# A change to a kernel

A Trainium2 kernel in raw Bass. Each change is traced through the code before it is run; then its result is given, and at the end why.

## The inputs

From the reference program:

~~~python
kernel_name = 'mk_adaln_d2_jaxref_r8_3ce3ea'
~~~

The reference program's inputs, by name, type and shape:

~~~text
L0_attn_x: float32 [16, 256, 128]
L0_attn_Wq: float32 [128, 128]
L0_attn_bq: float32 [128]
L0_attn_Wk: float32 [128, 128]
L0_attn_bk: float32 [128]
L0_attn_Wv: float32 [128, 128]
L0_attn_bv: float32 [128]
L0_attn_Wpos: float32 [128, 128]
L0_attn_Wout: float32 [128, 128]
L0_attn_bout: float32 [128]
L0_attn_u_bias: float32 [16, 8]
L0_attn_v_bias: float32 [16, 8]
L0_attn_ln_gamma: float32 [128]
L0_attn_ln_beta: float32 [128]
L0_ffn_router_w: float32 [8, 128]
L0_ffn_w_gate: float32 [8, 256, 128]
L0_ffn_w_up: float32 [8, 256, 128]
L0_ffn_w_down: float32 [8, 128, 256]
L0_c: float32 [16, 128]
L0_wmod: float32 [128, 768]
L1_attn_wq: float32 [128, 128]
L1_attn_bq: float32 [128]
L1_attn_wk: float32 [128, 128]
L1_attn_bk: float32 [128]
L1_attn_wv: float32 [128, 128]
L1_attn_bv: float32 [128]
L1_attn_wo: float32 [128, 128]
L1_attn_bo: float32 [128]
L1_ffn_w_gate: float32 [352, 128]
L1_ffn_w_up: float32 [352, 128]
L1_ffn_w_down: float32 [128, 352]
L1_c: float32 [16, 128]
L1_wmod: float32 [128, 768]
~~~

## The kernel

This version passes the check below. Parts that the changes do not touch are left out, as marked.

~~~python
from contextlib import ExitStack
import numpy as np
import concourse.bass as bass
from concourse import mybir
F32 = mybir.dt.float32
F16 = mybir.dt.float16
I32 = mybir.dt.int32
ALU = mybir.AluOpType
ACT = mybir.ActivationFunctionType
AX_X = mybir.AxisListType.X
B, T, D = 16, 256, 128
H, DH = 16, 8
N = B * T
NT = N // 128
PAIRS = NT // 2
IL = 128 // B
HID, E = 256, 8
FF = 352
NPOS = 2 * T - 1
ND = D + H
SCALE = float(DH) ** -0.5
C_POS, C_BD, C_ID, C_TOT = 0, 512, 640, 768
# ... lines 23 to 38 left out
class Chain:
    def __init__(self, eng, sem):
        self.eng, self.sem, self.n, self.base = eng, sem, 0, 0
    def __call__(self, ins):
        self.n += 1
        ins.then_inc(self.sem, 1)
        self.eng.wait_ge(self.sem, self.base + self.n)
def adaln_program(nc, a, out):
    consts = nc.inline_tensor(shape_constants(), name="shape_constants").ap()
# ... lines 48 to 52 left out
    pos_d = nc.dram_tensor("positions_split", [H, 3, DH, 512], F16, kind="Internal").ap()
# ... lines 54 to 58 left out
    def sem(name):
        return outer.enter_context(nc.semaphore(name))
    with outer:
        R1 = sb("R1", [128, N], F32, outer)
        R2 = sb("R2", [128, NT, D], F32, outer)
        CON = sb("CON", [128, C_TOT], F32, outer)
        MOD = [sb(f"MOD{l}", [128, 6, D], F32, outer) for l in range(2)]
# ... lines 66 to 68 left out
        LN = sb("LN", [128, 6, NT], F32, outer)
        PS = outer.enter_context(nc.psum_tensor("PS", [128, 8, 512], F32))
        XX = sb("XX", [128, 4 * N], F16, outer)
        YY = sb("YY", [128, 4 * N], F16, outer)
        RN = sb("RN", [E, 128], F32, outer)
        RT2 = sb("RT2", [128, 2, E], F16, outer)
        banks = [PS[:, i, :] for i in range(8)]
        XP, XC = ([XX[:, (2 * i + j) * N:(2 * i + j + 1) * N] for j in range(2)] for i in range(2))
        YP, YC = ([YY[:, (2 * i + j) * N:(2 * i + j + 1) * N] for j in range(2)] for i in range(2))
        WGN, WUN, WDN = (YY[:, N * i:N * i + N].bitcast(F32).rearrange("p (k d) -> p k d", k=16) for i in range(3))
# ... lines 79 to 87 left out
        COL = sb("COL", [128, 8], F32, at)
        CTR = sb("CTR", [128, 2, 128], F32, at)
        BVR = sb("BVR", [128, 128], F32, at)
        BOUT = sb("BOUT", [128, 128], F32, at)
        WQT, WKT, WPT, WVT, WOT = (sb(n, [128, 128], F32, at) for n in ("WQT", "WKT", "WPT", "WVT", "WOT"))
# ... lines 93 to 96 left out
        TM = [sb(f"TM{j}", [128, 288], F16, at) for j in range(2)]
# ... lines 98 to 102 left out
        P = [REG[:, 4096 * j:4096 * j + 4096] for j in range(2)]
# ... lines 104 to 109 left out
        WMOD = [P[1][:, 512 + 6 * D * l:512 + 6 * D * (l + 1)] for l in range(2)]
        WN = P[1][:, 512 + 12 * D:512 + 17 * D].rearrange("p (w d) -> p w d", w=5)
        HN = P[0].rearrange("p (n d) -> p n d", n=NT)
# ... lines 113 to 135 left out
        VN = sb("VN", [128, B, 2, 130], F32, l1)
        EX = [sb(f"EX{j}", [128, 512], F32, l1) for j in range(2)]
        RL = [sb(f"RL{j}", [128, 512], F32, l1) for j in range(2)]
        KVM = sb("KVM", [128, B, ND], F32, l1)
# ... lines 140 to 143 left out
        HN3 = sb("HN3", [128, NT, D], F32, ff)
        XQ = sb("XQ", [128, NT, D], F32, ff)
        QS = [t.bitcast(F32) for t in (XX[:, 0:2 * N], XX[:, 2 * N:4 * N])]
        AM = [sb(f"AM{j}", [128, NT * 8], F32, ff) for j in range(3)]
# ... lines 148 to 152 left out
        XT = [sb(f"XT{j}", [128, 2, 128], F32, ff) for j in range(2)]
        HT = sb("HT", [128, 2, 3, 128], F32, ff)
        YB = [sb(f"YB{j}", [128, 2, 128], F32, ff) for j in range(2)]
        pair_buffers = [[QS[j][:, 2 * FF * v:2 * FF * (v + 1)].rearrange("p (k s) -> p k s", s=16) for j in range(2)]
# ... lines 157 to 163 stand in the diff
        loop_per = [0]
        pre_ready, gap_ready, l_kkm, f_xt, f_q = (sem(s) for s in ("pre_ready", "gap_ready", "l_kkm", "f_xt", "f_q"))
        pe_prep, prep_done = sem("pe_prep"), sem("prep_done")
        h_ready, t_done, t_evac = sem("h_ready"), sem("t_done"), sem("t_evac")
        var_ready, rstd_ready = sem("var_ready"), sem("rstd_ready")
        proj, high_done, stage, v_mm, v_done = (sem(s) for s in ("proj", "high_done", "stage", "v_mm", "v_done"))
        zeroed = sem("zeroed")
        x_in = [sem(f"x_in{p}") for p in range(2)]
        y_in = [sem(f"y_in{p}") for p in range(2)]
        max_mm, max_done, neg_ready = (sem(s) for s in ("max_mm", "max_done", "neg_ready"))
        neg_in = [sem(f"neg_in{i}") for i in range(2)]
        st_mm, exp_done, pv_mm, ev_done = (sem(s) for s in ("st_mm", "exp_done", "pv_mm", "ev_done"))
        den_out, den_in, rec_ready, rec_out, rec_in, norm_done, num_out = (sem(s) for s in (
            "den_out", "den_in", "rec_ready", "rec_out", "rec_in", "norm_done", "num_out"))
        t_den_out, t_den_in, t_rec_out, t_rec_in, t_norm, t_num_out = (sem(s) for s in (
            "t_den_out", "t_den_in", "t_rec_out", "t_rec_in", "t_norm", "t_num_out"))
        o_in, o_mm, o_add = sem("o_in"), sem("o_mm"), sem("o_add")
        ld_moe, ld_l1, ld_ff = (sem(s) for s in ("ld_moe", "ld_l1", "ld_ff"))
        m_tr, m_ev, lg_mm, cmb = sem("m_tr"), sem("m_ev"), sem("lg_mm"), sem("cmb")
        gu_mm, sg_done, h_done, y_mm, acc_done = (sem(s) for s in ("gu_mm", "sg_done", "h_done", "y_mm", "acc_done"))
        l_q, l_ex, l_qd, l_kv, l_kvd, l_kk, l_kkd = (sem(s) for s in (
            "l_q", "l_ex", "l_qd", "l_kv", "l_kvd", "l_kk", "l_kkd"))
        l_nd, l_ndd, l_o, l_od = (sem(s) for s in ("l_nd", "l_ndd", "l_o", "l_od"))
        f_w, f_tr, f_ev, f_gu, f_sg, f_h, f_ht, f_hv, f_y, f_out = (sem(s) for s in (
            "f_w", "f_tr", "f_ev", "f_gu", "f_sg", "f_h", "f_ht", "f_hv", "f_y", "f_out"))
        f_ye, f_yg, x_round = sem("f_ye"), sem("f_yg"), sem("x_round")
        stored = sem("stored")
        block = outer.enter_context(nc.Block())
# ... lines 192 to 198 stand in the diff
        def key_row(b):
# ... lines 200 to 218 stand in the diff
                p = h % 2
                src = pos_d[h]
                window = bass.AP(src.tensor, src.offset, [[64, 4], [512, 3 * DH], [1, 319]])
                sp.dma_start(TB[p][0:96, 0:319], window).then_inc(x_in[p], 16)
            def maximum_positions(h):
                p = h % 2
                src = pos_d[h, 0]
                window = bass.AP(src.tensor, src.offset, [[32, 8], [512, DH], [1, 287]])
                sp.dma_start(TM[p][0:64, 0:287], window).then_inc(y_in[p], 16)
# ... lines 228 to 230 left out
            def maximum_keys(h):
                sp.dma_start(KM[h % 2][:, :], khi_d[DH * h:DH * h + DH, :].rearrange("d (n j) -> n d j", n=B))\
                    .then_inc(y_in[h % 2], 16)
            def maximum_queries(h, src):
                for s in range(8):
                    sp.dma_start(YP[h % 2][8 * (7 - s):8 * (7 - s) + 8, :].rearrange("p (b s a) -> p s b a", b=B, s=8)[:, s],
                                 src.rearrange("p (b s a) -> p s b a", b=B, s=8)[:, s]).then_inc(y_in[h % 2], 16)
            def first_position_queries(h):
                p, rows = h % 2, slice(DH * h, DH * h + DH)
                for j in range(4):
                    cols = slice(1024 * (3 - j), 1024 * (3 - j) + 1024)
                    for k, part in enumerate(PARTS):
                        to = 24 * j + 8 * k
                        sp.dma_start(XP[p][to:to + 8, cols], NAT[NAT_QV + part][rows, cols]).then_inc(x_in[p], 16)
            def first_content_queries(h):
                p, rows = h % 2, slice(DH * h, DH * h + DH)
                for w in range(4):
                    for k, part in enumerate(PARTS):
                        to = 24 * w + 8 * k
                        sp.dma_start(XC[p][to:to + 8, :].rearrange("p (c w i) -> p w c i", c=4, w=4)[:, w],
                                     NAT[NAT_QU + part][rows, :].rearrange("p (c w i) -> p w c i", c=4, w=4)[:, w]).then_inc(x_in[p], 16)
            def score_queries(h):
                p = h % 2
                both, high = qv_d[h].rearrange("k d x -> (k d) x"), qv_d[h, 0]
                for j in range(4):
                    cols = slice(1024 * (3 - j), 1024 * (3 - j) + 1024)
                    sp.dma_start(XP[p][24 * j:24 * j + 16, cols], both[:, cols]).then_inc(x_in[p], 16)
                    sp.dma_start(XP[p][24 * j + 16:24 * j + 24, cols], high[:, cols]).then_inc(x_in[p], 16)
                both, high = (t.rearrange("p (c w i) -> p w c i", c=4, w=4)
                              for t in (qu_d[h].rearrange("k d x -> (k d) x"), qu_d[h, 0]))
                xc = XC[p][:, :].rearrange("p (c w i) -> p w c i", c=4, w=4)
                for w in range(4):
                    sp.dma_start(xc[24 * w:24 * w + 16, w], both[:, w]).then_inc(x_in[p], 16)
                    sp.dma_start(xc[24 * w + 16:24 * w + 24, w], high[:, w]).then_inc(x_in[p], 16)
            sp.wait_ge(prep_done, 4)
# ... lines 266 to 278 stand in the diff
                                 NAT[NAT_K + part][DH * h:DH * h + DH, :].rearrange("p (w x) -> p w x", w=4)).then_inc(k_first, 16)
            sp.wait_ge(khi_first, 16)
            for h in range(2):
                maximum_keys(h)
            sp.wait_ge(high_done, 16)
            maximum_queries(0, NQB[0:DH, :])
            sp.wait_ge(stage, 16)
# ... lines 286 to 288 left out
            sp.wait_ge(stage, 24)
# ... lines 290 to 342 left out
            sp.wait_ge(zeroed, 14)
            for k, w in enumerate(("gate", "up")):
                src = a["L1_ffn_w_" + w]
                at0 = 384 * k
                sp.dma_start(FN[:, at0:at0 + 256].rearrange("p (c d) -> p c d", c=2),
                             src[0:256, :].rearrange("(c p) d -> p c d", p=128)).then_inc(ld_ff, 16)
                sp.dma_start(FN[0:96, at0 + 256:at0 + 384], src[256:FF, :]).then_inc(ld_ff, 16)
            sp.dma_start(FN[:, 768:768 + FF], a["L1_ffn_w_down"]).then_inc(ld_ff, 16)
            with sp.Fori(0, NT // 4) as c:
                sp.wait_ge(f_out, 2 * c + 2)
                for l in range(IL):
                    sp.dma_start(out_tok[l][:, bass.ds(4 * c, 4), :],
                                 R2[B * l:B * (l + 1), bass.ds(4 * c, 4), :]).then_inc(stored, 16)
# ... lines 356 to 380 stand in the diff
                gp.tensor_tensor(bias, bias, gate, ALU.mult).then_inc(bias_done, 1)
                gp.wait_ge(bias_done, done)
                for c in range(8):
                    t = x[:, 4 * c:4 * c + 4, :]
                    last = gp.tensor_tensor(t, t, bias.unsqueeze(1).to_broadcast([128, 4, D]), ALU.add)
                last.then_inc(bias_done, 1)
                gp.wait_ge(bias_done, done + 1)
            def residual(products, x, tmp, done):
                for c in range(8):
# ... lines 390 to 406 stand in the diff
            gp.wait_ge(stage, 24)
            for part in range(2):
                gp.dma_start(qv_d[1:H, part], NAT[NAT_QV + part][DH:128, :]).then_inc(qv_out, 16)
# ... lines 410 to 415 stand in the diff
                gp.wait_ge(den_out, 16 * (h + 1))
                gp.dma_start(RC[h % 2][:, :], den_d[h % 2].rearrange("(p x) -> p x", p=128)).then_inc(den_in, 16)
            def normalise(h):
                p = h % 2
# ... lines 420 to 426 left out
                gp.tensor_tensor(EV[p], EV[p], RB[p], ALU.mult).then_inc(norm_done, 1)
                gp.wait_ge(norm_done, h + 1)
                for g in range(4):
                    gp.dma_start(R1[DH * h:DH * h + DH, :].rearrange("p (c g x) -> p c g x", c=4, g=4)[:, :, g],
# ... lines 431 to 434 left out
            residual(o_mul, R2, TMP, o_add)
# ... lines 436 to 447 left out
            gp.memset(FN[:, :], 0.0).then_inc(zeroed, 1)
# ... lines 449 to 451 left out
            for c in range(4):
                k = slice(BLOCKS * c, BLOCKS * (c + 1))
                gp.wait_ge(x_round, c + 1)
                gp.tensor_tensor(XQ[:, :, :].rearrange("p n (k s) -> p (n k) s", s=16)[:, k],
                                 QS[0][:, :].rearrange("p (k s) -> p k s", s=16)[:, k],
                                 AM[2][:, k].unsqueeze(2).to_broadcast([128, BLOCKS, 16]), ALU.mult).then_inc(h_ready, 2)
            def output(m, v):
# ... lines 459 to 462 left out
                x = R2[:, bass.ds(2 * m, 2), :]
                gp.tensor_tensor(x, x, YB[v][:, :, :], ALU.add).then_inc(f_out, 1)
            def scale_hidden(m, v):
                gp.wait_ge(f_round, m + 1)
                q = HQ[v][:, :, :].rearrange("p u (k s) -> p (u k) s", s=16)
                gp.tensor_tensor(q, pair_buffers[v][0],
                                 pair_buffers[v][4].unsqueeze(2).to_broadcast([128, 2 * FF // 16, 16]), ALU.mult).then_inc(f_q, 1)
            gp.sem_inc(f_q, 1)
# ... lines 471 to 478 left out
        @block.scalar
        def _(act):
            A = nc.scalar.activation
# ... lines 482 to 503 stand in the diff
                    A(NQB[:, :].rearrange("p (b i) -> p b i", b=B)[:, :, 32 * chunk:32 * chunk + 32],
# ... lines 505 to 510 stand in the diff
                act.dma_start(row[:, half], NEG[half][:, :]).then_inc(neg_in[half], 16)
            def content_rows(h, src, batches):
# ... lines 513 to 519 stand in the diff
            shift_row(0, 0)
            shift_row(0, 1)
            for h in range(H):
                for u in range(8):
# ... lines 524 to 532 left out
                    A(P[jt][:, 1024 * up:1024 * up + 1024].rearrange("p (k x) -> p k x", k=2), ST[u % 2], ACT.Exp).then_inc(exp_done, 1)
# ... lines 534 to 543 left out
            for c in range(12):
# ... lines 545 to 547 left out
                A(W2[w][:, 0, k4, :], t, ACT.Copy, scale=WS).then_inc(m_ev, 1)
            act.wait_ge(m_tr, 13)
            A(RT2[:, 0, :], banks[4][:, 0:E], ACT.Copy, scale=WS).then_inc(m_ev, 1)
            act.wait_ge(num_out, 64 * (H - 1))
            act.wait_ge(t_num_out, 64)
            for c in range(8):
                if c >= 2:
                    act.wait_ge(o_mm, c - 1)
                A(OB[c % 2].rearrange("p (q a b) -> p q a b", q=4, a=8), NUM[:, c % 2::2, c // 2], ACT.Copy).then_inc(o_in, 1)
            centre(3, R2, HN1, centred)
            for c in range(8):
                act.wait_ge(t_done, 8 + c + 1)
                cols = slice(512 * c, 512 * c + 512)
                A(XH[:, 0, cols], banks[4 + c % 2][:, :], ACT.Copy)
                A(R1[:, cols], banks[4 + c % 2][:, :], ACT.Copy).then_inc(t_evac, 1)
            act.wait_ge(gap_ready, 1)
            A(M1[2][:, :, :], M1[2][:, :, :], ACT.Exp).then_inc(cmb, 1)
            def high_hidden(tc, k):
                act.wait_ge(hb_done, 16 * tc + k + 3)
                act.wait_ge(y_mm, 8 * tc + k // 2 + 1)
                A(HH[k % 4][:, 0, :], HB[k % 2][:, :], ACT.Copy).then_inc(hi_done, 1)
            with act.Fori(0, 8) as tc:
                for k in range(16):
                    act.wait_ge(gu_mm, 16 * tc + k + 1)
                    act.wait_ge(hb_done, 16 * tc + k + 1)
                    A(SG[k % 2][:, :], banks[k % 2][:, :], ACT.Silu, scale=1.0 / WS).then_inc(sg_done, 1)
# ... lines 574 to 577 left out
            for c in range(8):
                act.wait_ge(t_done, 16 + c + 1)
                A(R1[:, 512 * c:512 * c + 512], banks[4 + c % 2][:, :], ACT.Copy).then_inc(t_evac, 1)
            act.wait_ge(ld_l1, 128)
            for c in range(8):
# ... lines 583 to 585 left out
                A(EX[c % 2][:, :], banks[c % 2][:, :], ACT.Exp, bias=BQ1[:, 0:1]).then_inc(l_ex, 1)
            for c in range(16):
# ... lines 588 to 591 left out
                A(EX[c % 2][:, 0:256].rearrange("p (j d) -> p j d", j=2), KN[:, c, :, :], ACT.Exp).then_inc(l_ex, 1)
            for c in range(8):
                act.wait_ge(l_tr, c + 1)
                A(R1_bi[:, 2 * c:2 * c + 2, :], banks[6 + c % 2].rearrange("p (b i) -> p b i", b=2), ACT.Copy).then_inc(l_ev, 1)
            centre(5, R2, HN3, centred)
            def evacuate_x(chunks):
                for c in chunks:
                    act.wait_ge(t_done, 24 + c + 1)
                    A(R1[:, 512 * c:512 * c + 512], banks[4 + c % 2][:, :], ACT.Copy).then_inc(t_evac, 1)
            evacuate_x(range(6))
            def stationary(m, v):
                A(XT[v][:, :, :], R1[:, bass.ds(256 * m, 256)].rearrange("p (u t) -> p u t", u=2), ACT.Copy).then_inc(f_xt, 1)
            def evacuate_output(m, v):
# ... lines 605 to 607 left out
                A(YB[v][:, :, :], PS[:, 6:8, 0:128], ACT.Copy).then_inc(f_ye, 1)
            def silu_gate(m):
                act.wait_ge(f_gu, m + 1)
                A(SGP[:, :, :], gate_up[:, :, 0], ACT.Silu).then_inc(f_sg, 1)
            def evacuate_hidden(m):
# ... lines 613 to 616 left out
                A(HT[0:96, :, 2, :], t[0:96, :, 2], ACT.Copy).then_inc(f_hv, 1)
            act.sem_inc(f_hv, 1)
            act.sem_inc(f_ye, 1)
            act.wait_ge(t_evac, 30)
# ... lines 621 to 624 left out
            act.wait_ge(t_evac, 32)
# ... lines 626 to 644 left out
                if m + 3 < PAIRS:
                    stationary(m + 3, (m + 1) % 2)
                evacuate_output(m, m % 2)
        @block.tensor
# ... lines 649 to 669 stand in the diff
                    if c >= 2:
                        pe.wait_ge(t_evac, 8 * k + c - 1)
# ... lines 672 to 680 stand in the diff
                mm(bank, (WKT, WQT, WQT)[kind][:, :],
# ... lines 682 to 687 stand in the diff
                    pe.wait_ge(v_done, c - 1)
                for j in range(4):
                    b, jt = 2 * c + j // 2, j % 2
                    last = mm(banks[6 + c % 2][:, 128 * j:128 * j + 128],
                              R1_bi[:, b, 128 * jt:128 * jt + 128], WVT[:, :], start=True, stop=True)
                last.then_inc(v_mm, 1)
            pe.wait_ge(stage, 24)
            pe.wait_ge(v_done, 8)
            def maximum_scores(h, kk):
# ... lines 697 to 701 left out
                yp = YP[p][:, :].rearrange("p (m a) -> p a m", a=32)
                yc = YC[p][:, :].rearrange("p (m a) -> p a m", a=32)
                for half in range(2):
                    a = 2 * kk + half
                    o = banks[4 + kk % 2][:, T * half:T * half + T]
                    mm(o, yp[:, a], TM[p][:, 31 - a:31 - a + T], start=True, stop=False)
# ... lines 708 to 762 left out
            for c in range(12):
                if c >= 2:
                    pe.wait_ge(w_low, c - 1)
                src = (WGN, WUN, WDN)[c // 4]
# ... lines 767 to 780 left out
            pe.wait_ge(t_evac, 16)
# ... lines 782 to 808 left out
            pe.sem_inc(y_mm, 2)
# ... lines 810 to 823 left out
            pe.wait_ge(t_evac, 24)
            pe.wait_ge(ld_l1, 128)
            for c in range(8):
                if c >= 2:
                    pe.wait_ge(l_qd, c - 1)
                mm(banks[c % 2], L1W[:, 0, :], R1[:, 512 * c:512 * c + 512], start=True, stop=True).then_inc(l_q, 1)
# ... lines 830 to 889 left out
            pe.sem_inc(f_y, 1)
            pe.sem_inc(f_ht, 1)
# ... lines 892 to 899 left out
            def hidden_and_down(m, v):
# ... lines 901 to 909 left out
                for u in range(2):
                    for c in range(3):
                        k = (128, 128, 96)[c]
                        last = mm(banks[6 + u][:, 0:128], HT[0:k, u, c, :], WD1[0:k, c, :], start=(c == 0), stop=(c == 2))
# ... lines 914 to 916 left out
            pe.wait_ge(t_evac, 32)
# ... lines 918 to 923 left out
            hidden_and_down(PAIRS - 1, 1)
        @block.vector
        def _(ve):
            TT, TS, STT = nc.vector.tensor_tensor, nc.vector.tensor_scalar, nc.vector.scalar_tensor_tensor
# ... lines 928 to 935 stand in the diff
                me, mo = STAT[:, tiles, 1], STAT[:, tiles, 4]
                mean, var, t = LN[:, 0, tiles], LN[:, 1, tiles], LN[:, 4, tiles]
                TT(t, me, mo, ALU.subtract)
                TT(mean, me, mo, ALU.add)
                step(TT(var, STAT[:, tiles, 2], STAT[:, tiles, 5], ALU.add))
                TS(mean, mean, -0.5, None, ALU.mult)
                step(TT(t, t, t, ALU.mult))
                step(TS(t, t, 0.25, 1e-5, ALU.mult, ALU.add))
                STT(var, var, 1.0 / D, t, ALU.mult, ALU.add).then_inc(var_ready, 1)
            def scaled(order, dst, scale):
                for c in range(8):
# ... lines 947 to 990 stand in the diff
            for c in range(24):
                kind, chunk, bank = projection(c)
                cols = slice(512 * chunk, 512 * chunk + 512)
# ... lines 994 to 999 stand in the diff
                TT(VB[:, 2 * c:2 * c + 2, :, :, 0:DH], banks[6 + c % 2].rearrange("p (b j h e) -> p b j h e", b=2, j=2, e=DH),
                   BVR[:, :].rearrange("p (h e) -> p h e", e=DH).unsqueeze(1).unsqueeze(1).to_broadcast([128, 2, 2, H, DH]),
                   ALU.add).then_inc(v_done, 1)
# ... lines 1003 to 1007 left out
            def negate(h, half):
                ve.wait_ge(max_done, 16 * h + 8 * half + 8)
                if h:
                    ve.wait_ge(neg_in[half], 16 * h)
                TS(NEG[half][:, :], MX[h % 2][:, 16 * half:16 * half + 16], -1.0, None, ALU.mult).then_inc(neg_ready, 1)
# ... lines 1013 to 1040 left out
            def weights_low(chunks):
                for c in chunks:
# ... lines 1043 to 1045 left out
                    STT(W2[w][:, 1, k4, :], t, WS, W2[w][:, 0, k4, :], ALU.mult, ALU.subtract).then_inc(w_low, 1)
# ... lines 1047 to 1053 left out
            TT(EV[p_end], EV[p_end], RB[p_end], ALU.mult).then_inc(t_norm, 1)
            weights_low(range(8, 12))
            ve.wait_ge(m_ev, 13)
            STT(RT2[:, 1, :], banks[4][:, 0:E], WS, RT2[:, 0, :], ALU.mult, ALU.subtract).then_inc(w_low, 1)
            def gate_projection(c, bank, gate, tmp, product, added):
                if c >= 2:
                    ve.wait_ge(added, c - 1)
                TT(tmp.rearrange("p (n d) -> p n d", n=4), bank.rearrange("p (n d) -> p n d", n=4),
                   gate.unsqueeze(1).to_broadcast([128, 4, D]), ALU.mult).then_inc(product, 1)
            for c in range(8):
                ve.wait_ge(o_mm, c + 1)
# ... lines 1065 to 1071 stand in the diff
                ve.wait_ge(t_evac, 8 + c + 1)
                cols = slice(512 * c, 512 * c + 512)
                TT(XH[:, 1, cols], R1[:, cols], XH[:, 0, cols], ALU.subtract).then_inc(x_high, 1)
            ve.wait_ge(pool, E)
            ve.wait_ge(lg_mm, 1)
            lg = banks[6].rearrange("p (n s e) -> p s n e", s=2, e=E)
            step(TS(LG[0][:, :, :], lg[:, 0], 1.0 / WS, None, ALU.mult))
            step(STT(LG[0][:, :, :], lg[:, 1], 1.0 / WS, LG[0][:, :, :], ALU.mult, ALU.add))
            def best(src, onehot, top, rank):
                step(nc.vector.tensor_reduce(top[:, :, 0], src[:, :, :], AX_X, ALU.max))
                step(TT(onehot[:, :, :], src[:, :, :], top[:, :, :].to_broadcast(wide), ALU.is_ge))
                step(TT(LG[2][:, :, :], onehot[:, :, :], RANK[:, :, :], ALU.mult))
                step(nc.vector.tensor_reduce(rank[:, :, 0], LG[2][:, :, :], AX_X, ALU.max))
                step(TT(onehot[:, :, :], LG[2][:, :, :], rank[:, :, :].to_broadcast(wide), ALU.is_equal))
            best(LG[0], LG[1], M1[0], M1[1])
            step(STT(LG[0][:, :, :], LG[1][:, :, :], -3.0e38, LG[0][:, :, :], ALU.mult, ALU.add))
            best(LG[0], LG[3], M1[2], M1[3])
            TT(M1[2][:, :, :], M1[2][:, :, :], M1[0][:, :, :], ALU.subtract).then_inc(gap_ready, 1)
            ve.wait_ge(cmb, 1)
            step(TS(M1[4][:, :, :], M1[2][:, :, :], 1.0, None, ALU.add))
# ... lines 1092 to 1107 left out
            def hidden_product(tc, k):
# ... lines 1109 to 1111 left out
                STT(HB[k % 2][:, :], banks[2 + k % 2], 1.0 / WS, SG[k % 2][:, :], ALU.mult, ALU.mult).then_inc(hb_done, 1)
            def low_hidden(tc, k):
                ve.wait_ge(hi_done, 16 * tc + k + 1)
                TT(HH[k % 4][:, 1, :], HB[k % 2][:, :], HH[k % 4][:, 0, :], ALU.subtract).then_inc(h_done, 1)
            def finish(tc):
                weigh(tc, E - 1)
                ve.wait_ge(acc_done, 8 * tc + 10)
                TT(ACC2[:, :, :], ACC[:, :, :], MOD[0][:, 5, :].unsqueeze(1).to_broadcast([128, 4, D]), ALU.mult).then_inc(cmbt, 1)
                ve.wait_ge(cmbt, 3 * tc + 2)
                x4 = R2[:, bass.ds(4 * tc, 4), :]
                TT(x4, x4, ACC2[:, :, :], ALU.add).then_inc(cmbt, 1)
            def chunk(tc, first):
# ... lines 1124 to 1139 left out
            chunk(0, True)
            with ve.Fori(1, 8) as tc:
                chunk(tc, False)
            weigh(7, E - 2)
# ... lines 1144 to 1150 stand in the diff
                STT(dst, e, 1.0, r, ALU.min, ALU.add).then_inc(done, 1)
            for c in range(8):
                ve.wait_ge(l_ex, c + 1)
                step(TS(RL[c % 2][:, :], banks[c % 2], BQ1[:, 0:1], 0.0, ALU.add, ALU.max))
                feature_map(QT[:, 512 * c:512 * c + 512], EX[c % 2][:, :], RL[c % 2][:, :], l_qd)
            def keys_values(b):
                ve.wait_ge(l_kv, b + 1)
                kv = banks[2 + b % 2].rearrange("p (j s d) -> p j s d", j=2, s=2)
                for s, dst in enumerate((KN[:, b, :, :], VN[:, b, :, 0:128])):
                    TT(dst, kv[:, :, s, :], BKV[:, 128 * s:128 * s + 128].unsqueeze(1).to_broadcast([128, 2, 128]),
                       ALU.add).then_inc(l_kvd, 1)
            def key_features(b):
                r = RL[b % 2][:, 0:256].rearrange("p (j d) -> p j d", j=2)
                ve.wait_ge(l_kvd, 2 * b + 2)
                step(TS(r, KN[:, b, :, :], 0.0, None, ALU.max))
# ... lines 1166 to 1169 left out
            for b in range(B):
# ... lines 1171 to 1173 left out
            for b in range(B):
                ve.wait_ge(l_kkm, b + 1)
                TT(KVM[:, b, 0:D], banks[4 + b % 2][:, 0:128], blockdiag, ALU.mult).then_inc(l_kkd, 1)
                TS(KVM[:, b, D:], blockdiag[:, 0:D:DH], banks[4 + b % 2][:, 128:129], None, ALU.mult).then_inc(l_kkd, 1)
            for c in range(8):
# ... lines 1179 to 1185 left out
                step(TS(z, nd[:, :, :, D:], 1e-6, None, ALU.add))
                step(nc.vector.reciprocal(z, z))
                TT(CT[c % 2][:, :].rearrange("p (b j h e) -> p b j h e", b=2, j=2, e=DH),
                   nd[:, :, :, 0:D].rearrange("p b j (h e) -> p b j h e", e=DH),
                   z.unsqueeze(4).to_broadcast([128, 2, 2, H, DH]), ALU.mult).then_inc(l_ndd, 1)
            for c in range(8):
                ve.wait_ge(l_o, c + 1)
                gate_projection(c, banks[4 + c % 2], MOD[1][:, 2, :], CT[c % 2][:, :], l_mul, l_od)
            def quantise(x, m, s, am, step=step):
                shape = list(x.shape)
                inv, scale = (v.unsqueeze(len(shape) - 1).to_broadcast(shape) for v in am[1:3])
                step(nc.vector.tensor_reduce(am[0], x, AX_X, ALU.max, apply_absolute_value=True))
                step(TS(am[2], am[0], float(np.float32(1.0) / np.float32(6.0)), 1e-12, ALU.mult, ALU.max))
                step(nc.vector.reciprocal(am[1], am[2]))
                step(STT(m, x, 2.0 ** -23 - 1.0, inv, ALU.mult, ALU.mult))
                step(TS(s.bitcast(I32), m.bitcast(I32), 0x40800000, 0x0B400000, ALU.bitwise_and, ALU.bitwise_or))
                step(STT(m, s, 1.5 * 2 ** 22, m, ALU.max, ALU.add))
# ... lines 1203 to 1209 stand in the diff
                t = [QS[j][:, 0:16 * nb].rearrange("p (k s) -> p k s", s=16) for j in range(2)]
                rounded, scale = quantise(w, t[0], t[1], [AM[j][:, 0:nb] for j in range(3)])
                step(rounded)
                step(TT(w, t[0], scale, ALU.mult))
            ve.sem_inc(f_w, 1)
# ... lines 1215 to 1217 left out
            nc.vector.tensor_copy(WD1[:, 0:2, :], banks[2][:, 0:256].rearrange("p (c d) -> p c d", c=2)).then_inc(f_ev, 1)
            nc.vector.tensor_copy(WD1[0:96, 2, :], banks[2][0:96, 256:384]).then_inc(f_ev, 1)
            scaled(3, HN3, MOD[1][:, 4, :])
            w = HN3[:, :, :].rearrange("p n (k s) -> p (n k) s", s=16)
# ... lines 1222 to 1228 stand in the diff
            loop_step = Chain(ve, loop_dve)
            steps_hidden, steps_pair = 6, 6
            def hidden(m, v, before):
                loop_step.n, loop_step.base = 0, before
# ... lines 1233 to 1236 left out
                TT(HQ[v][:, :, :], SGP[:, :, :], gate_up[:, :, 1], ALU.mult).then_inc(f_h, 1)
# ... lines 1238 to 1265 left out
~~~

## The check

Each version is built for the chip and then run in the instruction-level simulator with its race detector on. The run must end, and the outputs must be finite and agree with the reference within bounds. A version can fail by a data race, a semaphore race, a deadlock, NaN or inf, wrong values, a read of memory that it has not written, or a refusal by the build. The simulator fills memory that was never written with NaN and refuses most reads of bytes that still belong to an earlier tile.

## Change 1, to the kernel above

~~~diff
--- before.py
+++ after.py
@@ -157,7 +157,10 @@
                         + [AM[j][:, 2 * FF // 16 * v:2 * FF // 16 * (v + 1)] for j in range(3)] for v in range(2)]
         gate_up = PS[:, 0:4, 0:FF].rearrange("p (u w) f -> p u w f", w=2)
         ff.close()
-        ld_x, ld_con, ld_w, ld_c, ld_col = (sem(s) for s in ("ld_x", "ld_con", "ld_w", "ld_c", "ld_col"))
+        ld_con, ld_pos, ld_w, ld_col = (sem(s) for s in ("ld_con", "ld_pos", "ld_w", "ld_col"))
+        ld_x = [sem(f"ld_x{q}") for q in range(4)]
+        ld_c = sem("ld_c")
+        ld_mod = [sem(f"ld_mod{l}") for l in range(2)]
         dve, pool, act_s, pe_s = sem("dve_step"), sem("pool_step"), sem("act_step"), sem("pe_step")
         khi_first, k_first, khi_out, k_out, qvb_out, qv_out, qu_out, pos_out, ones_set, w_low, hb_done, hi_done, x_high, f_round, l_tr, l_ev, root_done, centred, scale_done, mod_ready, bias_done, o_mul, l_mul = (sem(s) for s in ("khi_first", "k_first", "khi_out", "k_out", "qvb_out", "qv_out", "qu_out", "pos_out", "ones_set", "w_low", "hb_done", "hi_done", "x_high", "f_round", "l_tr", "l_ev", "root_done", "centred", "scale_done", "mod_ready", "bias_done", "o_mul", "l_mul"))
         cmbt, loop_dve = sem("cmbt"), sem("loop_dve")
@@ -192,7 +195,11 @@
         x_tok = a["L0_attn_x"].rearrange("b (n l) d -> l b n d", l=IL)
         out_tok = out.rearrange("b (n l) d -> l b n d", l=IL)
         def projection(c):
-            return c // 8, c % 8, banks[(0, 1, 2, 3, 4, 5)[c % 6]]
+            kind, chunk = (1, c) if c < 4 else (0, c - 4) if c < 12 else (1, c - 8) if c < 16 else (2, c - 16)
+            return kind, chunk, banks[c % 6]
+        NORMS = ((1, 0), (1, 1), (1, 2), (2, 0), (1, 3), (2, 1), (2, 2), (2, 3))
+        def turn(norm, q):
+            return NORMS.index((norm, q)) + 1
         PARTS = (0, 1, 0)
         X_FIRST, X_LOADS = (16 * (12 + 12 + 2), 16 * (8 + 8 + 2)), 16 * (8 + 8 + 2)
         Y_LOADS = 16 * (8 + 16 + 2)
@@ -200,19 +207,26 @@
             return 8 * (4 * (b % 4) + b // 4)
         @block.sync
         def _(sp):
-            sp.dma_start(CON[:, :], consts).then_inc(ld_con, 16)
+            sp.dma_start(CON[:, C_BD:], consts[:, C_BD:]).then_inc(ld_con, 16)
             for l in range(2):
                 sp.dma_start(CTR[0:16, l, :], a[f"L{l}_c"]).then_inc(ld_c, 16)
-                sp.dma_start(WMOD[l], a[f"L{l}_wmod"]).then_inc(ld_c, 16)
-            for l in range(IL):
-                sp.dma_start(R2[B * l:B * (l + 1), :, :], x_tok[l]).then_inc(ld_x, 16)
+            def quarter(q):
+                for l in range(IL):
+                    sp.dma_start(R2[B * l:B * (l + 1), 8 * q:8 * q + 8, :], x_tok[l][:, 8 * q:8 * q + 8]).then_inc(ld_x[q], 16)
+            sp.dma_start(WMOD[0], a["L0_wmod"]).then_inc(ld_mod[0], 16)
+            quarter(0)
+            quarter(1)
+            sp.dma_start(WMOD[1], a["L1_wmod"]).then_inc(ld_mod[1], 16)
+            quarter(2)
             for i, w in enumerate(("Wq", "Wk", "Wv", "Wpos", "Wout")):
                 sp.dma_start(WN[:, i, :], a["L0_attn_" + w]).then_inc(ld_w, 16)
+            quarter(3)
             for i, v in enumerate(("bq", "bk", "u_bias", "v_bias", "ln_gamma", "ln_beta")):
                 src = a["L0_attn_" + v]
                 src = src.rearrange("(p o) -> p o", o=1) if len(src.shape) == 1 else \
                     src.rearrange("h (d o) -> (h d) o", o=1)
                 sp.dma_start(COL[:, i:i + 1], src).then_inc(ld_col, 16)
+            sp.dma_start(CON[:, :C_BD], consts[:, :C_BD]).then_inc(ld_pos, 16)
             for dst, v in ((BVR, "bv"), (BOUT, "bout")):
                 sp.dma_start(dst[:, :], a["L0_attn_" + v].partition_broadcast(128)).then_inc(ld_col, 16)
             def positions(h):
@@ -266,13 +280,13 @@
             for k, part in enumerate((0, 0, 1)):
                 sp.dma_start(pos_d[:, k, :, 0:NPOS], PT[:, part, 0:NPOS]).then_inc(pos_out, 16)
             sp.wait_ge(pos_out, 48)
-            sp.wait_ge(zeroed, 10)
+            sp.wait_ge(zeroed, 13)
             for h in range(2):
                 positions(h)
                 maximum_positions(h)
-            sp.wait_ge(high_done, 8)
+            sp.wait_ge(high_done, 12)
             sp.dma_start(khi_d[0:2 * DH, :], NAT[NAT_K][0:2 * DH, :]).then_inc(khi_first, 16)
-            sp.wait_ge(stage, 8)
+            sp.wait_ge(stage, 12)
             for h in range(2):
                 for k, part in enumerate((0, 0, 1)):
                     sp.dma_start(k4_d[h, :, k].rearrange("w d x -> d w x"),
@@ -356,25 +370,29 @@
             sp.wait_ge(stored, 16 * IL * (NT // 4))
         @block.gpsimd
         def _(gp):
-            for t in (*YP, *YC, *XP, *XC):
+            gp.memset(LN[:, 5, :], -0.5).then_inc(zeroed, 1)
+            for t in (*YP, *YC, *TM):
                 gp.memset(t[:, :].bitcast(F32), 0.0).then_inc(zeroed, 1)
-            for t in TM:
-                gp.memset(t[:, :].bitcast(F32), 0.0).then_inc(zeroed, 1)
-            gp.memset(LN[:, 5, :], -0.5).then_inc(zeroed, 1)
-            gp.wait_ge(zeroed, 11)
+            gp.wait_ge(zeroed, 7)
             for t in KC:
                 gp.memset(t[96:97, :, :], 1.0).then_inc(zeroed, 1)
-            gp.wait_ge(zeroed, 13)
+            gp.wait_ge(zeroed, 9)
+            def quarter_root(n, q):
+                tiles = slice(8 * q, 8 * q + 8)
+                gp.wait_ge(var_ready, turn(n, q))
+                gp.tensor_tensor(LN[:, 2, tiles], LN[:, 1, tiles], LN[:, 5, tiles], ALU.pow).then_inc(root_done, 1)
+                gp.wait_ge(root_done, turn(n, q))
+                gp.tensor_tensor(LN[:, 3, tiles], LN[:, 0, tiles], LN[:, 2, tiles], ALU.mult).then_inc(rstd_ready, 1)
             def inverse_root(n):
                 for half in range(2):
                     tiles = slice(NT // 2 * half, NT // 2 * (half + 1))
-                    gp.wait_ge(var_ready, 2 * n - 1 + half)
+                    gp.wait_ge(var_ready, 2 * n + 3 + half)
                     gp.tensor_tensor(LN[:, 2, tiles], LN[:, 1, tiles], LN[:, 5, tiles], ALU.pow).then_inc(root_done, 1)
-                    gp.wait_ge(root_done, 2 * n - 1 + half)
+                    gp.wait_ge(root_done, 2 * n + 3 + half)
                     gp.tensor_tensor(LN[:, 3, tiles], LN[:, 0, tiles], LN[:, 2, tiles], ALU.mult).then_inc(rstd_ready, 1)
             def shifted(order, dst, shift, ready):
                 for c in range(8):
-                    gp.wait_ge(scale_done, 8 * order + c + 1)
+                    gp.wait_ge(scale_done, 8 * (order - 1) + c + 1)
                     t = dst[:, 4 * c:4 * c + 4, :]
                     gp.tensor_tensor(t, t, shift.unsqueeze(1).to_broadcast([128, 4, D]), ALU.add).then_inc(ready, 1)
             def residual_bias(bias, gate, x, done):
@@ -390,17 +408,15 @@
                     gp.wait_ge(products, c + 1)
                     gp.tensor_tensor(R2[:, 4 * c:4 * c + 4, :], tmp[c % 2].rearrange("p (n d) -> p n d", n=4),
                                      x[:, 4 * c:4 * c + 4, :], ALU.add).then_inc(done, 1)
+            for n, q in NORMS:
+                quarter_root(n, q)
+            for t in (*XP, *XC):
+                gp.memset(t[:, :].bitcast(F32), 0.0).then_inc(zeroed, 1)
             gp.memset(V[:, :], 1.0).then_inc(ones_set, 1)
-            inverse_root(1)
-            gp.wait_ge(mod_ready, 1)
-            shifted(0, HN, MOD[0][:, 0, :], pre_ready)
-            inverse_root(2)
-            gp.wait_ge(h_ready, 8)
-            residual_bias(BOUT[:, :], MOD[0][:, 2, :], R2, 1)
             rest = slice(2 * DH, 128)
-            gp.wait_ge(high_done, 8)
+            gp.wait_ge(high_done, 12)
             gp.dma_start(khi_d[rest, :], NAT[NAT_K][rest, :]).then_inc(khi_out, 16)
-            gp.wait_ge(stage, 8)
+            gp.wait_ge(stage, 12)
             for k, part in enumerate((0, 0, 1)):
                 for w in range(4):
                     gp.dma_start(k4_d[2:H, w, k], NAT[NAT_K + part][rest, 1024 * w:1024 * w + 1024]).then_inc(k_out, 16)
@@ -410,6 +426,10 @@
             for part in range(2):
                 gp.dma_start(qu_d[1:H, part], NAT[NAT_QU + part][DH:128, :]).then_inc(qu_out, 16)
             gp.dma_start(qvb_d[rest, :], NQB[rest, :]).then_inc(qvb_out, 16)
+            gp.wait_ge(mod_ready, 1)
+            gp.wait_ge(h_ready, 8)
+            gp.wait_ge(ld_col, 128)
+            residual_bias(BOUT[:, :], MOD[0][:, 2, :], R2, 1)
             def sums_to_dram(h):
                 gp.wait_ge(ev_done, h + 1)
                 gp.dma_start(den_d[h % 2].rearrange("(g x) -> g x", g=4), EV[h % 2][DH:128:32, :]).then_inc(den_out, 16)
@@ -482,22 +502,18 @@
             act.wait_ge(pe_prep, 1)
             for l in range(2):
                 A(CTR[:, l, 0:16], banks[l][:, 0:16], ACT.Silu).then_inc(act_s, 1)
-            def centre(k, src, dst, done, before=0):
-                for n in range(NT):
-                    if n % (NT // 2) == 0:
-                        act.wait_ge(rstd_ready, 2 * k - 1 + n // (NT // 2))
-                    last = A(dst[:, n, :], src[:, n, :], ACT.Identity, bias=LN[:, 3, n:n + 1], scale=LN[:, 2, n:n + 1])
-                    if n % 4 == 3:
+            def centre_quarter(n, q, src, done):
+                act.wait_ge(rstd_ready, turn(n, q))
+                for t in range(8 * q, 8 * q + 8):
+                    last = A(HN[:, t, :], src[:, t, :], ACT.Identity, bias=LN[:, 3, t:t + 1], scale=LN[:, 2, t:t + 1])
+                    if t % 4 == 3:
                         last.then_inc(done, 1)
-            act.wait_ge(ld_x, 128)
-            centre(1, R2, HN, centred)
-            centre(2, HN, HN, h_ready)
-            act.wait_ge(ld_col, 128)
-            for c in range(8):
-                act.wait_ge(t_done, c + 1)
-                A(R1[:, 512 * c:512 * c + 512], banks[4 + c % 2][:, :], ACT.Identity,
-                  bias=COL[:, 5:6], scale=COL[:, 4:5]).then_inc(t_evac, 1)
-            for c in range(24):
+            def transposed_quarter(q):
+                for c in (2 * q, 2 * q + 1):
+                    act.wait_ge(t_done, c + 1)
+                    A(R1[:, 512 * c:512 * c + 512], banks[4 + c % 2][:, :], ACT.Identity,
+                      bias=COL[:, 5:6], scale=COL[:, 4:5]).then_inc(t_evac, 1)
+            def projected(c):
                 kind, chunk, bank = projection(c)
                 act.wait_ge(proj, c + 1)
                 if kind == 1:
@@ -505,6 +521,33 @@
                       bank.rearrange("p (i b) -> p b i", b=B), ACT.Identity, bias=VEC3[:, 1:2])
                 A(NAT[2 * kind][:, 512 * chunk:512 * chunk + 512], bank, ACT.Identity,
                   bias=VEC3[:, kind:kind + 1]).then_inc(high_done, 1)
+            def centre(k, src, dst, done, before=0):
+                for n in range(NT):
+                    if n % (NT // 2) == 0:
+                        act.wait_ge(rstd_ready, 2 * k + 3 + n // (NT // 2))
+                    last = A(dst[:, n, :], src[:, n, :], ACT.Identity, bias=LN[:, 3, n:n + 1], scale=LN[:, 2, n:n + 1])
+                    if n % 4 == 3:
+                        last.then_inc(done, 1)
+            for q in range(3):
+                act.wait_ge(ld_x[q], 128)
+                centre_quarter(1, q, R2, centred)
+            centre_quarter(2, 0, HN, h_ready)
+            act.wait_ge(ld_x[3], 128)
+            centre_quarter(1, 3, R2, centred)
+            act.wait_ge(ld_col, 128)
+            transposed_quarter(0)
+            centre_quarter(2, 1, HN, h_ready)
+            projected(0)
+            projected(1)
+            transposed_quarter(1)
+            centre_quarter(2, 2, HN, h_ready)
+            projected(2)
+            projected(3)
+            transposed_quarter(2)
+            centre_quarter(2, 3, HN, h_ready)
+            transposed_quarter(3)
+            for c in range(4, 24):
+                projected(c)
             def shift_row(n, half):
                 act.wait_ge(neg_ready, 2 * n + half + 1)
                 row = XC[n % 2][96:97, :].rearrange("p (m t a) -> p t m a", t=2, a=16)
@@ -513,7 +556,7 @@
                 for b in batches:
                     act.dma_start(YC[h % 2][key_row(b):key_row(b) + 8, T * b:T * b + T],
                                   src[:, T * b:T * b + T]).then_inc(y_in[h % 2], 16)
-            act.wait_ge(zeroed, 10)
+            act.wait_ge(zeroed, 13)
             act.wait_ge(high_done, 24)
             for h in range(2):
                 content_rows(h, NAT[NAT_QU][DH * h:DH * h + DH, :], range(B))
@@ -649,21 +692,19 @@
         def _(pe):
             mm, tr = nc.tensor.matmul, nc.tensor.transpose
             pe.wait_ge(ld_con, 16)
-            pe.wait_ge(ld_c, 64)
+            pe.wait_ge(ld_c, 32)
             for l in range(2):
                 last = tr(banks[l][:, 0:16], CTR[0:16, l, :], ident[0:16, 0:16])
             last.then_inc(pe_prep, 1)
             pe.wait_ge(prep_done, 1)
             for l in range(2):
+                pe.wait_ge(ld_mod[l], 16)
                 mm(banks[2 * l], CTR[:, l, :], WMOD[l][:, 0:512], start=True, stop=True)
-                last = mm(banks[2 * l + 1][:, 0:256], CTR[:, l, :], WMOD[l][:, 512:768], start=True, stop=True)
-            last.then_inc(pe_prep, 1)
+                mm(banks[2 * l + 1][:, 0:256], CTR[:, l, :], WMOD[l][:, 512:768], start=True, stop=True).then_inc(pe_prep, 1)
             pe.wait_ge(ld_w, 80)
             for i in range(4):
                 last = tr(banks[6][:, 128 * i:128 * i + 128], WN[:, i, :], ident)
             tr(banks[7][:, 0:128], WN[:, 4, :], ident).then_inc(pe_prep, 1)
-            pe.wait_ge(prep_done, 3)
-            mm(banks[7][:, 0:NPOS], WPT[:, :], CON[:, C_POS:C_POS + NPOS], start=True, stop=True).then_inc(pe_prep, 1)
             def transposes(k, src, chunks=range(8)):
                 for c in chunks:
                     pe.wait_ge(h_ready, 8 * k + c + 1)
@@ -672,9 +713,7 @@
                     for j in range(4):
                         last = tr(banks[4 + c % 2][:, 128 * j:128 * j + 128], src[:, 4 * c + j, :], ident)
                     last.then_inc(t_done, 1)
-            transposes(0, HN)
-            pe.wait_ge(t_evac, 8)
-            for c in range(24):
+            def project(c):
                 kind, chunk, bank = projection(c)
                 if c >= 6:
                     pe.wait_ge(stage, c - 5)
@@ -682,6 +721,19 @@
                    (R1_bi[:, 8 * (chunk % 2) + chunk // 2:8 * (chunk % 2) + chunk // 2 + 5:4, :],
                     R1[:, 512 * chunk:512 * chunk + 512], R1_bi[:, 2 * chunk:2 * chunk + 2, :])[kind],
                    start=True, stop=True).then_inc(proj, 1)
+            for q in range(4):
+                transposes(0, HN, (2 * q, 2 * q + 1))
+                if q == 0:
+                    pe.wait_ge(prep_done, 3)
+                if q < 2:
+                    pe.wait_ge(t_evac, 2 * q + 2)
+                    project(2 * q)
+                    project(2 * q + 1)
+            pe.wait_ge(ld_pos, 16)
+            mm(banks[7][:, 0:NPOS], WPT[:, :], CON[:, C_POS:C_POS + NPOS], start=True, stop=True).then_inc(pe_prep, 1)
+            pe.wait_ge(t_evac, 8)
+            for c in range(4, 24):
+                project(c)
             pe.wait_ge(prep_done, 4)
             for c in range(8):
                 if c >= 2:
@@ -928,8 +980,9 @@
             step = Chain(ve, dve)
             ve.sem_inc(hb_done, 2)
             ve.sem_inc(acc_done, 2)
-            def statistics(src, half):
-                tiles = slice(NT // 2 * half, NT // 2 * (half + 1))
+            def half_tiles(half):
+                return slice(NT // 2 * half, NT // 2 * (half + 1))
+            def statistics(src, tiles):
                 for n in range(tiles.start, tiles.stop):
                     last = nc.vector.bn_stats(STAT[:, n, :], src[:, n, :])
                 step(last)
@@ -947,44 +1000,65 @@
                     ve.wait_ge(centred, 8 * order + c + 1)
                     t = dst[:, 4 * c:4 * c + 4, :]
                     TT(t, t, scale.unsqueeze(1).to_broadcast([128, 4, D]), ALU.mult).then_inc(scale_done, 1)
-            ve.wait_ge(ld_x, 128)
-            for half in range(2):
-                statistics(R2, half)
-            ve.wait_ge(act_s, 2)
-            for l in range(2):
-                last = nc.vector.tensor_copy(CTR[:, l, 16:128].rearrange("p (r b) -> p r b", b=16),
-                                             CTR[:, l, 0:16].unsqueeze(1).to_broadcast([128, 7, 16]))
-            last.then_inc(prep_done, 1)
-            ve.wait_ge(pe_prep, 2)
-            for l in range(2):
+            def input_statistics(q):
+                ve.wait_ge(ld_x[q], 128)
+                statistics(R2, slice(8 * q, 8 * q + 8))
+            def modulated(q):
+                scale, shift = (MOD[0][:, m, :].unsqueeze(1).to_broadcast([128, 4, D]) for m in (1, 0))
+                for c in (2 * q, 2 * q + 1):
+                    t = HN[:, 4 * c:4 * c + 4, :]
+                    ve.wait_ge(centred, c + 1)
+                    last = TT(t, t, scale, ALU.mult)
+                step(last)
+                for c in (2 * q, 2 * q + 1):
+                    t = HN[:, 4 * c:4 * c + 4, :]
+                    last = TT(t, t, shift, ALU.add)
+                step(last)
+            def modulation(l):
+                ve.wait_ge(pe_prep, 2 + l)
                 nc.vector.tensor_copy(MOD[l][:, 0:4, :], banks[2 * l].rearrange("p (m d) -> p m d", m=4))
                 step(nc.vector.tensor_copy(MOD[l][:, 4:6, :], banks[2 * l + 1][:, 0:256].rearrange("p (m d) -> p m d", m=2)))
                 for m in (1, 4):
-                    step(TS(MOD[l][:, m, :], MOD[l][:, m, :], 1.0, None, ALU.add))
+                    last = TS(MOD[l][:, m, :], MOD[l][:, m, :], 1.0, None, ALU.add)
+                step(last)
+            def gates(l):
                 for m in (2, 5):
                     gate, sign = MOD[l][:, m, :], LNS[:, :]
                     step(TS(sign, gate, 0.0, 2.0, ALU.is_ge, ALU.mult))
                     step(STT(gate, gate, -1.0, gate, ALU.mult, ALU.max))
                     step(TS(gate, gate, 0.25, None, ALU.max))
                     step(STT(gate, sign, -1.0, gate, ALU.add, ALU.mult))
+            ve.wait_ge(act_s, 2)
+            for l in range(2):
+                last = nc.vector.tensor_copy(CTR[:, l, 16:128].rearrange("p (r b) -> p r b", b=16),
+                                             CTR[:, l, 0:16].unsqueeze(1).to_broadcast([128, 7, 16]))
+            last.then_inc(prep_done, 1)
+            input_statistics(0)
+            input_statistics(1)
+            modulation(0)
+            modulated(0)
+            input_statistics(2)
+            statistics(HN, slice(0, 8))
+            modulation(1)
+            modulated(1)
+            input_statistics(3)
+            statistics(HN, slice(8, 16))
             ve.wait_ge(ld_col, 128)
             step(TT(VEC3[:, 1:2], COL[:, 0:1], COL[:, 3:4], ALU.add))
             step(TT(VEC3[:, 2:3], COL[:, 0:1], COL[:, 2:3], ALU.add))
             step(TS(VEC3[:, 1:3], VEC3[:, 1:3], SCALE, None, ALU.mult))
             nc.vector.tensor_copy(VEC3[:, 0:1], COL[:, 1:2]).then_inc(prep_done, 1)
-            ve.sem_inc(mod_ready, 1)
-            scaled(0, HN, MOD[0][:, 1, :])
-            for half in range(2):
-                ve.wait_ge(pre_ready, 4 * half + 4)
-                statistics(HN, half)
-            ve.wait_ge(pe_prep, 3)
+            ve.wait_ge(pe_prep, 4)
             nc.vector.tensor_copy(WPT[:, :], banks[6][:, 384:512])
             TS(WQT[:, :], banks[6][:, 0:128], SCALE, None, ALU.mult)
             nc.vector.tensor_copy(WKT[:, :], banks[6][:, 128:256])
             nc.vector.tensor_copy(WVT[:, :], banks[6][:, 256:384])
             step(nc.vector.tensor_copy(WOT[:, :], banks[7][:, 0:128]))
             ve.sem_inc(prep_done, 1)
-            ve.wait_ge(pe_prep, 4)
+            for q in (2, 3):
+                modulated(q)
+                statistics(HN, slice(8 * q, 8 * q + 8))
+            ve.wait_ge(pe_prep, 5)
             step(nc.vector.tensor_copy(PT[:, 0, 0:NPOS], banks[7][:, 0:NPOS]))
             step(TT(PT[:, 1, 0:NPOS], banks[7][:, 0:NPOS], PT[:, 0, 0:NPOS], ALU.subtract))
             ve.sem_inc(prep_done, 1)
@@ -994,6 +1068,9 @@
                 ve.wait_ge(high_done, c + 1)
                 STT(NAT[2 * kind + 1][:, cols], bank, VEC3[:, kind:kind + 1], NAT[2 * kind][:, cols],
                     ALU.add, ALU.subtract).then_inc(stage, 1)
+            for l in range(2):
+                gates(l)
+            ve.sem_inc(mod_ready, 1)
             ve.wait_ge(ones_set, 1)
             for c in range(8):
                 ve.wait_ge(v_mm, c + 1)
@@ -1065,7 +1142,7 @@
                 gate_projection(c, banks[2 + c % 2], MOD[0][:, 2, :], TMP[c % 2], o_mul, o_add)
             for half in range(2):
                 ve.wait_ge(o_add, 4 * half + 4)
-                statistics(R2, half)
+                statistics(R2, half_tiles(half))
             scaled(1, HN1, MOD[0][:, 4, :])
             wide = [128, NT, E]
             for c in range(8):
@@ -1144,7 +1221,7 @@
             finish(7)
             ve.wait_ge(cmbt, 24)
             for half in range(2):
-                statistics(R2, half)
+                statistics(R2, half_tiles(half))
             scaled(2, HN2, MOD[1][:, 1, :])
             ve.wait_ge(ld_l1, 128)
             def feature_map(dst, e, r, done):
@@ -1203,7 +1280,7 @@
                 return STT(m, s, 1.5 * 2 ** 22, m, ALU.max, ALU.subtract), scale
             for half in range(2):
                 ve.wait_ge(l_od, 4 * half + 4)
-                statistics(R2, half)
+                statistics(R2, half_tiles(half))
             ve.wait_ge(ld_ff, 80)
             for lo, nb in ((0, 48), (768, FF // 16)):
                 w = FN[:, lo:lo + 16 * nb].rearrange("p (k s) -> p k s", s=16)
@@ -1222,7 +1299,7 @@
             BLOCKS = NT * D // 16 // 4
             for c in range(4):
                 k = slice(BLOCKS * c, BLOCKS * (c + 1))
-                ve.wait_ge(pre_ready, 8 + 2 * c + 2)
+                ve.wait_ge(pre_ready, 2 * c + 2)
                 t = [QS[j][:, :].rearrange("p (k s) -> p k s", s=16)[:, k] for j in range(2)]
                 rounded, scale = quantise(w[:, k], t[0], t[1], [AM[j][:, k] for j in range(3)])
                 rounded.then_inc(x_round, 1)
~~~

### Trace

1. Hunks, in order.
- Semaphores: `ld_x` becomes four, `ld_mod` two, `ld_pos` new.
- `projection(c)` is reordered, on `banks[c % 6]`. `NORMS`/`turn` are new.
- SP loads: CON is split at C_BD, R2 loads by quarters, and WMOD gets its own semaphores.
- SP thresholds: `zeroed` 10→13, `high_done` 8→12, `stage` 8→12.
- Pool: memset order changes, `quarter_root` is added, `inverse_root` and `shifted` get new offsets, XP/XC memsets and the residual bias move later.
- ACT: `centre_quarter`, `transposed_quarter` and `projected` are interleaved; `centre` uses `2 * k + 3`; `zeroed` 13.
- PE: waits `ld_c` 32 and `ld_mod`; `pe_prep` gains one increment; four projections run among the transposes; the position matmul moves later.
- DVE: statistics by tile slice, shift applied on DVE, gates moved after the projections, `pre_ready` threshold lowered by 8.

2. Loads. `quarter(q)` issues 8 DMAs on `ld_x[q]`, 128 in total, which ACT and DVE wait for in full. x_tok[l] has n = 256/8 = 32, so 8q:8q+8 fits for q = 3 (24:32). `ld_c` receives two DMAs, 32. Each `ld_mod[l]` receives one, 16. `ld_col` receives 6 + 2 DMAs, 128. The Trainium skill's DMA page warns that partial counts on a shared semaphore prove nothing; every wait here takes the full total. `ident` lies at 640, in the part covered by `ld_con`; columns 0:512 are read only after `pe.wait_ge(ld_pos, 16)`.

3. `zeroed`. LN gives 1, YP/YC/TM six more (7), KC two (9), XP/XC four (13), and FN the 14th. Could a consumer meet an unzeroed XP or XC? SP now waits 13 before its later query loads and ACT waits 13 before its row writes. Could the late XC memset wipe KC's ones? The views of XX printed are XP and XC; KC's own definition is left out. KC's row 96 must be ones while `XC[n % 2][96:97]` holds the shift row, so the two are live together and cannot share bytes. LN row 5 precedes its first use through `gp.wait_ge(zeroed, 7)`.

4. Norm turns. The DVE calls run input 0, input 1, input 2, HN 0, input 3, HN 1, HN 2, HN 3. `NORMS` lists exactly (1,0),(1,1),(1,2),(2,0),(1,3),(2,1),(2,2),(2,3), so `var_ready`, `root_done` and `rstd_ready` reach 1 to 8 in that order. Norm 3 then expects 9 and 10: 2·3+3 = 9. The last, k = 5, expects 13 and 14, the end of 8 + 3·2.

5. Can HN statistics overwrite LN while norm 1 still reads it? For q = 0, `modulated(0)` waits `centred` 1 and 2. ACT raises these after its reads of LN 2 and 3, and those follow Pool's `rstd_ready`. DVE writes LN 0, 1, 4 for (2,0) afterwards, and Pool writes LN 2, 3 after `var_ready` 4. For q = 3 the wait is `centred` 8, reached by centre (1,3). ACT gives `centred` in quarter order 0, 1, 2, 3, with (2,0) counted on `h_ready`. The chain closes for every quarter.

6. HN itself: ACT writes it, DVE scales and shifts in place, `step(last)` waits after both passes, `statistics` reads, and ACT rewrites after `rstd_ready` of turn (2,q). In `modulated` only the last of two multiplies increments; the skill's GPSIMD warning about unsynchronised cores does not bear on DVE, whose queue the skill calls strict FIFO, and the wait is on the later completion. MOD[0] rows 0 and 1 are ready because `modulation(0)` ends in `step(last)` first.

7. `pe_prep`: CTR transposes 1, modulation 0 → 2, modulation 1 → 3, weights → 4, positions → 5. DVE waits 2, 3, 4, 5. `prep_done`: CTR 1, VEC3 2, weights 3, PT 4. PE needs 1, then 3 and then 4; SP needs 4. No count is off.

8. Banks. CTR transposes sit in 0 and 1; ACT reads them, DVE waits `act_s` 2, and only then does `prep_done` 1 let PE overwrite them. Projections 0 and 1 use banks 0, 1, and 2 and 3 use banks 2, 3; DVE drained all four before `prep_done` 3, which PE awaits at q = 0. Transposes keep 4, 5 and weights 6, 7. Projection 4 takes bank 4 after `t_evac` 8. Projection 6 waits `stage` 1, which follows both ACT's read and DVE's read of bank 0; projection 23 waits `stage` 18, freeing c = 17, bank 5. The position matmul hits bank 7 after `prep_done` 3, and V matmuls wait `prep_done` 4. The skill's PSUM page makes a same-bank access by two engines an error; none is left unordered here.

9. Projection order: c 0–3 give kind 1 chunks 0–3, c 4–11 kind 0, c 12–15 kind 1 chunks 4–7, c 16–23 kind 2. Kind 1 reads contiguous R1: chunks 0, 1 need `t_evac` 2, and chunks 2, 3 need 4, as waited. Keys are complete at 12, NQB at `high_done` 16, QV parts at `stage` 16. The remaining waits 16 and 24 fit.

10. Deadlock? ACT reaches `transposed_quarter(0)` after `h_ready` 2, so PE can transpose. PE stops at `prep_done` 3, which DVE reaches needing only `centred` 4, all loads and `pe_prep` 4. ACT's centre (2,1) needs turn 6, from DVE before its `pe_prep` 4 wait. Projections 0, 1 then run; PE's c = 2 needs `h_ready` 3, already issued before ACT's `projected(0)`. Middle trip: PE q = 2 needs `h_ready` 5, 6 from centre (2,2), before `transposed_quarter(2)`. Last: q = 3 follows centre (2,3). Position matmul, PT and stages follow. No cycle.

11. Does early ACT writing of NAT[2] and NQB collide with HN still being transposed? HN is `P[0]`, a view of REG; NAT and NQB are defined in left-out lines, so the overlap cannot be checked. Formerly all transposes preceded these writes, so sharing would have been legal before. The printed lines show no overlap.

12. Pool's residual bias: `mod_ready` follows both `gates`, `h_ready` 8 follows ACT's R2 reads, and `ld_col` 128 covers BOUT. Pool's roots are done long before, so DVE never depends on that wait. V's ones and XP/XC come after the roots; `ones_set` is awaited before VB is written.

13. Removed increments: order 0 no longer raises `scale_done` or `pre_ready`. `8 * (order - 1)` and `2 * c + 2` match. `scaled` still uses `8 * order` because `centred` keeps its 8. The three later `statistics(R2, half)` calls became `half_tiles(half)`.

14. Weighing: counters, banks and in-place HN close. The riskiest new access is projections into banks 0–3 and R1 while transposes continue; `pe.wait_ge(prep_done, 3)` and `pe.wait_ge(t_evac, 2 * q + 2)` close it. The residual doubt is a hidden NAT/HN overlap, which would be a race. The forecast is a pass.

Verdict before the run: it passes the check (chance of passing: 83 in 100).

### Result

The version passed the check. It also gave the right result on a Trainium2 chip.

## Why change 1 passed

A near version failed with a semaphore race:

~~~text
SemaphoreRace: PE (I-2663) waits for semaphore $108 ld_c0 >= 16, which can be met by SP (I-53) (incremented it to 16) and also by SP (I-54) (incremented it to 32): on hardware the wait may pass after either.
~~~

From that version to this one:

~~~diff
--- before.py
+++ after.py
@@ -160,5 +160,6 @@
         ld_con, ld_pos, ld_w, ld_col = (sem(s) for s in ("ld_con", "ld_pos", "ld_w", "ld_col"))
         ld_x = [sem(f"ld_x{q}") for q in range(4)]
-        ld_c = [sem(f"ld_c{l}") for l in range(2)]
+        ld_c = sem("ld_c")
+        ld_mod = [sem(f"ld_mod{l}") for l in range(2)]
         dve, pool, act_s, pe_s = sem("dve_step"), sem("pool_step"), sem("act_step"), sem("pe_step")
         khi_first, k_first, khi_out, k_out, qvb_out, qv_out, qu_out, pos_out, ones_set, w_low, hb_done, hi_done, x_high, f_round, l_tr, l_ev, root_done, centred, scale_done, mod_ready, bias_done, o_mul, l_mul = (sem(s) for s in ("khi_first", "k_first", "khi_out", "k_out", "qvb_out", "qv_out", "qu_out", "pos_out", "ones_set", "w_low", "hb_done", "hi_done", "x_high", "f_round", "l_tr", "l_ev", "root_done", "centred", "scale_done", "mod_ready", "bias_done", "o_mul", "l_mul"))
@@ -208,14 +209,13 @@
         def _(sp):
             sp.dma_start(CON[:, C_BD:], consts[:, C_BD:]).then_inc(ld_con, 16)
-            def modulation_operands(l):
-                sp.dma_start(CTR[0:16, l, :], a[f"L{l}_c"]).then_inc(ld_c[l], 16)
-                sp.dma_start(WMOD[l], a[f"L{l}_wmod"]).then_inc(ld_c[l], 16)
+            for l in range(2):
+                sp.dma_start(CTR[0:16, l, :], a[f"L{l}_c"]).then_inc(ld_c, 16)
             def quarter(q):
                 for l in range(IL):
                     sp.dma_start(R2[B * l:B * (l + 1), 8 * q:8 * q + 8, :], x_tok[l][:, 8 * q:8 * q + 8]).then_inc(ld_x[q], 16)
-            modulation_operands(0)
+            sp.dma_start(WMOD[0], a["L0_wmod"]).then_inc(ld_mod[0], 16)
             quarter(0)
             quarter(1)
-            modulation_operands(1)
+            sp.dma_start(WMOD[1], a["L1_wmod"]).then_inc(ld_mod[1], 16)
             quarter(2)
             for i, w in enumerate(("Wq", "Wk", "Wv", "Wpos", "Wout")):
@@ -693,11 +693,11 @@
             mm, tr = nc.tensor.matmul, nc.tensor.transpose
             pe.wait_ge(ld_con, 16)
+            pe.wait_ge(ld_c, 32)
             for l in range(2):
-                pe.wait_ge(ld_c[l], 16)
                 last = tr(banks[l][:, 0:16], CTR[0:16, l, :], ident[0:16, 0:16])
             last.then_inc(pe_prep, 1)
             pe.wait_ge(prep_done, 1)
             for l in range(2):
-                pe.wait_ge(ld_c[l], 32)
+                pe.wait_ge(ld_mod[l], 16)
                 mm(banks[2 * l], CTR[:, l, :], WMOD[l][:, 0:512], start=True, stop=True)
                 mm(banks[2 * l + 1][:, 0:256], CTR[:, l, :], WMOD[l][:, 512:768], start=True, stop=True).then_inc(pe_prep, 1)
~~~

The easiest place to break was the first PE wait on the modulation loads. In the near version `ld_c[l]` counted two DMAs, the CTR load and the WMOD load, and PE waited `pe.wait_ge(ld_c[l], 16)` before transposing `CTR[0:16, l, :]`. The message says that wait on `ld_c0` can be met by SP I-53 (to 16) or I-54 (to 32). By the issue order these are likely the CTR and the WMOD load of layer 0.

The rule comes from the message, and the Trainium skill's DMA page agrees: each DMA engine posts its own increment, so two DMAs in flight on one semaphore can fill an early threshold before the first has fully landed.

Here `ld_c` counts only the two CTR loads and PE waits for their sum, `pe.wait_ge(ld_c, 32)`. Each WMOD load has its own semaphore and `pe.wait_ge(ld_mod[l], 16)`. `ld_x[q]`, awaited at 128, follows the same pattern with eight DMAs. No threshold on these semaphores stands below its full total.

The original kernel put all four loads on `ld_c` and waited 64, also the full total.

The other reworked counts fit too: `turn` runs 1 to 8, and later halves start at `2 * k + 3`, 9 for k = 3.

The trace in hindsight. Step 2 decided the point on which the near version failed: it counted `ld_c` as "two DMAs, 32" and each `ld_mod[l]` as one, 16, and required full totals.

Step 3 is false in "The views of XX printed are XP and XC": `QS` is also a printed view of XX. It serves the later feed-forward part, so the finding stands. Step 14 is false in "projections into banks 0–3 and R1": `project` writes only the banks and reads R1. Step 12 is false in "DVE never depends on that wait": DVE later awaits `o_add`, which Pool raises in `residual` after that wait. No cycle follows, because DVE raises `mod_ready` before it reaches any wait on `o_add`.

Step 3 on KC and step 11 on NAT rested on left-out lines. The run reported no race on either in the simulator, and the chip result was right; the NAT/HN layout itself stays unseen.

To carry over. When a change splits or regroups DMA loads over semaphores, add up every DMA on each semaphore and check that each wait asks for the full sum of the DMAs it counts, and that every other DMA on that semaphore is ordered after the wait or after the DMAs the wait counts.
